# A change to a kernel

A Trainium2 kernel in raw Bass. Each change is traced through the code before it is run; then its result is given, and at the end why.

## The inputs

From the reference program:

~~~python
kernel_name = 'mk_macaron_d1_jaxref_r8_658e68'
_drawn_inputs = setup_inputs
def setup_inputs(seed: int=0):
    np.random.seed(seed)
    _w = jnp.asarray
    def _L0_attn_setup():
        import jax, jax.numpy as jnp
        import numpy as np
        D_MODEL = 128
        N_HEADS = 16
        HEAD_DIM = D_MODEL // N_HEADS
        SCALE = HEAD_DIM ** (-0.5)
        def apply_rotary(x):
            seq_len = x.shape[-2]
            freqs = 10000.0 ** (jnp.arange(0, HEAD_DIM, 2.0, dtype=jnp.float32) / HEAD_DIM)
            t = jnp.arange(seq_len, dtype=jnp.float32)
            angles = t[:, None] * freqs[None, :]
            sin = jnp.sin(angles)[None, None]
            cos = jnp.cos(angles)[None, None]
            x1, x2 = (x[..., ::2], x[..., 1::2])
            return jnp.concatenate([x1 * cos - x2 * sin, x2 * cos + x1 * sin], axis=-1)
        key = jax.random.key(seed)
        ks = jax.random.split(key, 5)
        B, T = (2, 256)
        std = D_MODEL ** (-0.5)
        return {'x': jax.random.normal(ks[0], (B, T, D_MODEL), dtype=jnp.float32), 'qkv_w': jax.random.normal(ks[1], (D_MODEL, 3 * D_MODEL), dtype=jnp.float32) * std, 'qkv_b': jnp.zeros((3 * D_MODEL,), dtype=jnp.float32), 'out_w': jax.random.normal(ks[2], (D_MODEL, D_MODEL), dtype=jnp.float32) * std, 'out_b': jnp.zeros((D_MODEL,), dtype=jnp.float32)}
    _L0_attn_in = _L0_attn_setup()
    def _L0_ffn_setup():
        import jax, jax.numpy as jnp
        import numpy as np
        B, T, C = (4, 256, 128)
        E, F, K = (8, 256, 2)
        key = jax.random.key(seed)
        k0, k1, k2, k3 = jax.random.split(key, 4)
        s = lambda d: 1.0 / np.sqrt(d)
        x = jax.random.normal(k0, (B, T, C), dtype=jnp.float32)
        Wr = jax.random.normal(k1, (E, C), dtype=jnp.float32) * s(C)
        W1 = jax.random.normal(k2, (E, 2 * F, C), dtype=jnp.float32) * s(C)
        W2 = jax.random.normal(k3, (E, C, F), dtype=jnp.float32) * s(F)
        return {'x': x, 'Wr': Wr, 'W1': W1, 'W2': W2}
    _L0_ffn_in = _L0_ffn_setup()
    _d = {'L0_attn_x': _L0_attn_in['x'], 'L0_attn_qkv_w': _L0_attn_in['qkv_w'], 'L0_attn_qkv_b': _L0_attn_in['qkv_b'], 'L0_attn_out_w': _L0_attn_in['out_w'], 'L0_attn_out_b': _L0_attn_in['out_b'], 'L0_ffn_Wr': _L0_ffn_in['Wr'], 'L0_ffn_W1': _L0_ffn_in['W1'], 'L0_ffn_W2': _L0_ffn_in['W2']}
    _x0 = _d['L0_attn_x']
    _d['L0_attn_x'] = jax.random.normal(jax.random.fold_in(jax.random.key(seed), 1), (4, 1024, 128), dtype=_x0.dtype)
    del _x0
    return _d
def setup_inputs(seed=0):
    import zlib
    import numpy as np
    out = dict(_drawn_inputs(seed))
    spreads = {'L0_attn_qkv_b': (0.0, 0.1), 'L0_attn_out_b': (0.0, 0.1)}
    factors = {}
    for name, (base, spread) in spreads.items():
        noise = np.random.default_rng([zlib.crc32(name.encode()), seed]).standard_normal(out[name].shape)
        drawn = base * np.exp(spread * noise) if base else spread * noise
        out[name] = jnp.asarray(drawn.astype(out[name].dtype))
    for name, factor in factors.items():
        out[name] = (out[name] * factor).astype(out[name].dtype)
    return out
~~~

## The kernel

This version passes the check below. Parts that the changes do not touch are left out, as marked.

~~~python
from contextlib import ExitStack
import numpy as np
import concourse.bass as bass
from concourse import mybir
F32 = mybir.dt.float32
BF16 = mybir.dt.bfloat16
F16 = mybir.dt.float16
U32 = mybir.dt.uint32
I32 = mybir.dt.int32
ALU = mybir.AluOpType
ACT = mybir.ActivationFunctionType
AX_X = mybir.AxisListType.X
P = 128
B, T, D = 4, 1024, 128
H, HD = 16, 8
E, F = 8, 256
N = B * T
EPS = 1e-5
BLK = 2 * F // P
X_SCALE = 2.0 ** 11
W_EXP = 14
TINY = 2.0 ** -99
SCALE = float(HD) ** -0.5
CH = 512
TPC = CH // P
NCH = N // CH
CPB = T // CH
NH = B * H
KB = T // P
PARTS = 3
K_PARTS = (0, 0, 0, 1, 1, 2)
Q_PARTS = (0, 1, 2, 0, 1, 0)
GROUPS = len(K_PARTS)
STACK = GROUPS * HD
ROWS = STACK + PARTS
HALF = 64
QUARTERS = 4
QW = T // QUARTERS
VW = 32
PIECE = H * CH // P
QSLOTS = 4
LAG = 2
PSLOTS = 8
HALVES = 2 * KB
MT_AT = 8
FIRST_MT_AT = 7
OUT_AT = 6
COPY_AT = 3
SCORE_BANKS = (0, 1, 2)
OUT_BANK = 7
MAX_BANK = 3
FIRST_PAIRS = 3
W_OPS = 5
NEWTON = 3
def at_least(eng, sem, count):
    if isinstance(count, int) and count <= 0:
        return
    eng.wait_ge(sem, count)
class Banks:
# ... lines 60 to 84 left out
    def back(last, n):
        return last and (last[0], last[1] - n, last[2])
BANKS = Banks()
class Order:
    def __init__(self, eng, sem):
        self.eng, self.sem, self.base, self.k = eng, sem, 0, 0
    def start(self, base):
        self.base, self.k = base, 0
    def mark(self, ins):
        self.k += 1
        ins.then_inc(self.sem, 1)
    def wait(self):
        self.eng.wait_ge(self.sem, self.base + self.k)
    def then(self, ins):
        self.mark(ins)
        self.wait()
def steps(eng, count, per, body):
    rounds = count // per
    for u in range(per):
        body(0, u)
    with eng.Fori(1, rounds - 1) as r:
        for u in range(per):
            body(r, u)
    for u in range(per):
        body(rounds - 1, u)
def build(nc, x_in, qkv_w, qkv_b, v_b, out_w, out_b, wr_t, w1_in, w2_t, cos_t, sin_t, out):
    q_stack = nc.dram_tensor("q_stack", (NH, STACK, T), BF16).ap()
    k_stack = nc.dram_tensor("k_stack", (NH, STACK, T), BF16).ap()
    rdens = nc.dram_tensor("rdens", (NCH, 2, H, QW), F32).ap()
    o_parts = nc.dram_tensor("o_parts", (NH, P, QW), F32).ap()
    with ExitStack() as ctx:
        def sb(name, shape, dt=F32):
            return ctx.enter_context(nc.sbuf_tensor(name, shape, dt))
        def sem(name):
            return ctx.enter_context(nc.semaphore(name))
        w1_scaled = sb("w1_scaled", [P, 2, BLK, D])
        row_max = sb("row_max", [P, E, BLK])
        row_pow = sb("row_pow", [P, E, BLK])
        w_scale = sb("w_scale", [P, E, BLK])
        unscale = sb("unscale", [P, E, BLK])
        w1_hi = sb("w1_hi", [P, E, 2 * F], F16)
        w1_lo = sb("w1_lo", [P, E, 2 * F], F16)
        w2 = sb("w2", [P, E, F // P, D])
# ... lines 128 to 138 left out
        X = sb("X", [P, N // P, D])
        V = sb("V", [P, B, H, KB, HD])
# ... lines 141 to 148 left out
        x_hi = sb("x_hi", [P, 2, CH], F16)
# ... lines 150 to 168 left out
        K_all = sb("K", [P, QSLOTS // 2, T], BF16)
        Q = [Q_all[u // 2 * HALF:(u // 2 + 1) * HALF, u % 2, :] for u in range(QSLOTS)]
        K = [K_all[u // 2 * HALF:(u // 2 + 1) * HALF, u % 2, :] for u in range(QSLOTS)]
        probs = sb("probs", [P, PSLOTS, T])
        w1_rows = [probs[:, e // 2, e % 2 * 2 * F:(e % 2 + 1) * 2 * F].rearrange("p (k d) -> p k d", k=BLK)
                   for e in range(E)]
        vh = sb("vh", [P, 2, KB, VW])
# ... lines 176 to 185 left out
        ps = ctx.enter_context(nc.psum_tensor("ps", [P, 8, 512], F32))
# ... lines 187 to 194 left out
        vpsum = ps[:, 7, :].rearrange("p (t h d) -> p t h d", t=TPC, h=H)
        score = [[ps[:, BANKS.key[u][i], :] for i in range(HALVES)] for u in range(QSLOTS)]
        maxps = [ps[:, MAX_BANK + 2 * s:MAX_BANK + 2 * s + 2, :] for s in range(2)]
        first_maxps = [ps[:, 2 * s:2 * s + 2, :] for s in range(FIRST_PAIRS)]
        mpsum = [ps[0:PARTS * KB, BANKS.row[u], 0:P // 2].bitcast(BF16) for u in range(QSLOTS)]
        opsum = [ps[:, BANKS.out[u], 0:QW] for u in range(QSLOTS)]
        expert_loaded = [sem(f"expert_loaded{e}") for e in range(E)]
        router_loaded = sem("router_loaded")
        w_loaded = sem("w_loaded")
        x_loaded = [sem("x_loaded0"), sem("x_loaded_rest")]
        consts_ready = sem("consts_ready")
        stacks_ready = sem("stacks_ready")
        pool_order = sem("pool_order")
        moments_order = sem("moments_order")
        rsqrt_order = sem("rsqrt_order")
        route_order = sem("route_order")
        xn_ready = sem("xn_ready")
        xT_in_psum = sem("xT_in_psum")
        xnT_ready = sem("xnT_ready")
        x_hi_ready = sem("x_hi_ready")
        x_lo_ready = sem("x_lo_ready")
        w_order = sem("w_order")
# ... lines 217 to 225 left out
        value_in_psum = sem("value_in_psum")
# ... lines 227 to 266 left out
        def alone(eng):
            eng.sem_inc(waits_passed, 1)
        block = ctx.enter_context(nc.Block())
        @block.sync
        def _(sp):
            def load_x(c0, c1, done):
                sp.dma_start(X[:, TPC * c0:TPC * c1, :],
                             x_in[CH * c0:CH * c1, :].rearrange("(t p) d -> p t d", p=P)).then_inc(done, 16)
            load_x(0, 1, x_loaded[0])
            sp.dma_start(wr[:], wr_t).then_inc(router_loaded, 16)
            for e in range(E):
                sp.dma_start(w1_rows[e], w1_in[e].rearrange("(k p) c -> p k c", p=P)).then_inc(expert_loaded[e], 16)
                sp.dma_start(w2[:, e, :, :], w2_t[:, e, :, :]).then_inc(expert_loaded[e], 16)
                if e == 0:
                    load_x(1, NCH, x_loaded[1])
            for where, weight in ((wqkv[:], qkv_w), (bqk[:], qkv_b), (bv[:], v_b.to_broadcast((P, D))), (wo[:], out_w),
                                  (bo[:], out_b.to_broadcast((P, D))), (cos[:], cos_t), (sin[:], sin_t)):
                sp.dma_start(where, weight).then_inc(w_loaded, 16)
            def store_parts(r, u):
                for w, stack, which in ((0, q_stack, Q_PARTS), (1, k_stack, K_PARTS)):
                    sp.wait_ge(lo_ready, 4 * r + 2 * u + w + 1)
                    for g, i in enumerate(which):
                        dst = stack[bass.ds(r * H, H), g * HD:(g + 1) * HD, u * CH:(u + 1) * CH]
                        sp.dma_start(dst, parts[:, w, i, :]).then_inc(stored[w], 16)
# ... lines 291 to 298 left out
            def load_head(r, u):
                n = QSLOTS * r + u
                at_least(sp, probs_used, KB * (n - QSLOTS + 1))
                for tile, stack in ((Q, q_stack), (K, k_stack)):
                    sp.dma_start(tile[u][0:STACK, :],
                                 stack[bass.ds(n, 1)].rearrange("n s t -> (n s) t")).then_inc(head_loaded[u], 16)
            def load_mrow(r, u):
                n = QSLOTS * r + u
                sp.wait_ge(mrow_ready, n + 1)
                sp.dma_start(Q[u][STACK:ROWS, :].rearrange("p (t c) -> p t c", t=KB),
                             mrow[:, u % 2, :]).then_inc(mrow_loaded[u], 16)
            def store_o(r, u):
                n = QSLOTS * r + u
                sp.wait_ge(ot_ready, n + 1)
                sp.dma_start(o_parts[bass.ds(n, 1)].rearrange("n p q -> (n p) q"), ot[:, u % 2, :]).then_inc(ot_stored[u % 2], 16)
            def later(r, u, by):
                return r + (u + by) // QSLOTS, (u + by) % QSLOTS
            sp.wait_ge(stacks_ready, 1)
            load_head(0, 0)
            load_head(0, 1)
# ... lines 319 to 323 left out
            def head(r, u, load=True, rows=True):
                if load:
                    load_head(*later(r, u, 3))
                if not (isinstance(r, int) and r == 0 and u == 0):
                    store_o(*later(r, u, -1))
                if rows:
                    load_mrow(*later(r, u, 1))
            def load_den(r, u):
                c = CPB * r + u
                at_least(sp, den_inverted, c)
                for a in range(2):
                    src = o_parts[bass.ds(r * H, H), VW * (2 * u + a) + HD, :].rearrange("h (s q) -> h s q", q=PIECE)
                    sp.dma_start(den[a * HALF:(a + 1) * HALF, :], src).then_inc(den_loaded, 16)
# ... lines 337 to 366 left out
            def store_out(c):
                sp.wait_ge(acc_done, E * (NCH + c + 1))
                row = c * CH
                sp.dma_start(out[bass.ds(row, CH), :].rearrange("(t p) d -> p t d", p=P),
                             X[:, bass.ds(c * TPC, TPC), :]).then_inc(out_stored, 16)
            load_att(0, 1)
            load_den(1, 0)
            def tail(r, u, att_ahead=True, den_ahead=True):
                if att_ahead:
                    load_att(r + 1, u)
                if den_ahead:
                    load_den(r + 1 + u, 1 - u)
                store_out(CPB * r + u)
# ... lines 380 to 388 left out
        def _(pool):
            seq = Order(pool, pool_order)
            seq.then(nc.gpsimd.memset(ident[:], 0.0))
            seq.then(nc.gpsimd.affine_select(out=ident[:], in_=ident[:], compare_op=ALU.not_equal, fill=1.0,
                                             base=0, pattern=[[-1, P]], channel_multiplier=1))
            for e in range(E):
                seq.then(nc.gpsimd.memset(expert_id[:, e:e + 1], float(e)))
            nc.gpsimd.tensor_copy(identb[:], ident[:]).then_inc(consts_ready, 1)
            seq.then(nc.gpsimd.memset(vh[:], 1.0))
            seq.then(nc.gpsimd.memset(K_all[32:HALF, :, :], 1.0))
            nc.gpsimd.memset(K_all[HALF + 32:P, :, :], 1.0).then_inc(stacks_ready, 1)
            pool.wait_ge(stacks_ready, 1)
            def split(r, u):
                for w in range(2):
                    z = 4 * r + 2 * u + w
                    pool.wait_ge(rot_ready, z + 1)
                    at_least(pool, mid_ready, z - 1)
                    nc.gpsimd.tensor_tensor(qf[:, w, :], rot[:, w, 0, :], rot[:, w, 1, :], ALU.add).then_inc(rot_sum, 1)
                    pool.wait_ge(rot_sum, z + 1)
                    pool.wait_ge(hi_ready, z + 1)
                    nc.gpsimd.tensor_tensor(rest[:, w, :], qf[:, w, :], parts[:, w, 0, :], ALU.subtract).then_inc(rest_ready, 1)
                    pool.wait_ge(rest_ready, z + 1)
                    pool.wait_ge(mid_ready, z + 1)
                    nc.gpsimd.tensor_tensor(parts[:, w, 2, :], rest[:, w, :], parts[:, w, 1, :], ALU.subtract).then_inc(lo_ready, 1)
            steps(pool, NCH, CPB, split)
            PER = 4
            order0 = seq.base + seq.k
            def max_parts(r, u):
                n = QSLOTS * r + u
                s = u % 2
                seq.start(PER * n + order0)
                pool.wait_ge(max_read, KB * (n + 1))
                at_least(pool, mT_in_psum, n - 1)
                alone(pool)
                seq.then(nc.gpsimd.tensor_scalar(negm[:, 0, :], mx[:, s, :], -1.0, None, ALU.mult))
                alone(pool)
                seq.then(nc.gpsimd.tensor_copy(mparts[:, s, 0, :], negm[:, 0, :]))
                seq.then(nc.gpsimd.tensor_tensor(negm[:, 1, :], negm[:, 0, :], mparts[:, s, 0, :], ALU.subtract))
                alone(pool)
                seq.then(nc.gpsimd.tensor_copy(mparts[:, s, 1, :], negm[:, 1, :]))
                nc.gpsimd.tensor_tensor(mparts[:, s, 2, :], negm[:, 1, :], mparts[:, s, 1, :], ALU.subtract).then_inc(mparts_ready, 1)
            def v_head(r, u):
                n = QSLOTS * r + u
                at_least(pool, probs_used, KB * (n - 1))
                alone(pool)
                nc.gpsimd.tensor_copy(vh[:, u % 2, :, 0:HD],
                                      V[:].rearrange("p b h k d -> p (b h) k d")[:, bass.ds(n, 1), :, :]
                                      .rearrange("p n k d -> p (n k) d")).then_inc(vh_ready, 1)
            pool.wait_ge(v_ready, NCH)
            pool.wait_ge(stacks_ready, 1)
            def head(r, u):
                max_parts(r, u)
                v_head(r, u)
            for u in range(QSLOTS):
                head(0, u)
            with pool.Fori(1, NH // QSLOTS - 1) as r:
                for u in range(QSLOTS):
                    head(r, u)
            for u in range(QSLOTS):
                head(NH // QSLOTS - 1, u)
        @block.scalar
        def _(sc):
            def xT_copy(p, k, bank=tpsum):
                sc.wait_ge(xT_in_psum, p + 1)
                at_least(sc, logits_in_psum, p - 1)
                nc.scalar.activation(xnT[:, k, :], bank, ACT.Copy).then_inc(xnT_ready, 1)
                at_least(sc, value_in_psum, 2 * E * (p - 1))
                nc.scalar.activation(x_hi[:, k, :], bank, ACT.Copy, scale=X_SCALE).then_inc(x_hi_ready, 1)
            def scale_rows(e):
                sc.wait_ge(w_order, W_OPS * (e + 1))
                sc.wait_ge(expert_loaded[e], 32)
                at_least(sc, wT_in_psum, e - 1)
                for k in range(BLK):
                    last = nc.scalar.activation(w1_scaled[:, e % 2, k, :], w1_rows[e][:, k, :], ACT.Copy,
                                                scale=w_scale[:, e, k:k + 1])
                last.then_inc(w_scaled, 1)
            def w_hi_part(e):
                sc.wait_ge(wT_in_psum, e + 1)
                nc.scalar.activation(w1_hi[:, e, :], wpsum[min(e, 1)], ACT.Copy).then_inc(w_hi_ready, 1)
            def x2T_copy(c):
                sc.wait_ge(x2T_in_psum, c + 1)
                at_least(sc, v_in_psum, c)
                nc.scalar.activation(x2T[:], tpsum, ACT.Copy).then_inc(x2T_ready, 1)
            def hi_part(c, w):
                sc.wait_ge(rot_sum, 2 * c + w + 1)
                at_least(sc, stored[w], 16 * GROUPS * c)
                nc.scalar.activation(parts[:, w, 0, :], qf[:, w, :], ACT.Copy).then_inc(hi_ready, 1)
            def mid_part(c, w):
                sc.wait_ge(rest_ready, 2 * c + w + 1)
                nc.scalar.activation(parts[:, w, 1, :], rest[:, w, :], ACT.Copy).then_inc(mid_ready, 1)
            def tanh_of_gap(p):
                sc.wait_ge(gap_ready, p + 1)
                nc.scalar.activation(tanh_gap[:], gap[:], ACT.Tanh, scale=0.5).then_inc(tanh_ready, 1)
            def ffn_chunk(p, k, more, back, weights):
                for e in range(E):
                    for j in range(2):
                        a = 2 * (E * p + e) + j
                        sc.wait_ge(gate_in_psum, a + 1)
                        at_least(sc, act_ready, a - 1)
                        nc.scalar.activation(sg[:, j, :], hid[2 * j], ACT.Silu,
                                             scale=unscale[:, e, 2 + j:3 + j]).then_inc(silu_done, 1)
                        if back is not None and e == 3 and j == 1:
                            x2T_copy(back)
# ... lines 492 to 507 left out
            def ffn(p0, with_qkv):
                def chunk(c, u, more=True, back=True, weights=False):
                    ffn_chunk(p0 + c, u, more, c - 1 if back and with_qkv else None, weights)
                chunk(0, 0, back=False, weights=with_qkv)
                chunk(1, 1)
                with sc.Fori(1, NCH // CPB - 1) as r:
                    for u in range(CPB):
                        chunk(CPB * r + u, u)
                chunk(NCH - 2, 0)
                chunk(NCH - 1, 1, more=False)
# ... lines 518 to 527 left out
            def mrow_copy(r, u, beside):
                n = QSLOTS * r + u
                sc.wait_ge(mT_in_psum, n + 1)
                if not (isinstance(r, int) and r == 0 and u < 2):
                    back = (u - 2) % QSLOTS
                    sc.wait_ge(mrow_loaded[back], 16 * (r + (1 if u >= 2 else 0)))
                nc.scalar.activation(mrow[:, u % 2, :], mpsum[beside], ACT.Copy).then_inc(mrow_ready, 1)
            def o_copy(r, u):
                n = QSLOTS * r + u
                sc.wait_ge(probs_used, KB * (n + 1))
                if not (isinstance(r, int) and r == 0 and u < 2):
                    sc.wait_ge(ot_stored[u % 2], 16 * (2 * r + u // 2))
                nc.scalar.activation(ot[:, u % 2, :], opsum[u], ACT.Copy).then_inc(ot_ready, 1)
# ... lines 541 to 567 left out
        def _(pe):
            def transposes(xs, bank=tpsum):
                for t in range(TPC):
                    last = nc.tensor.transpose(bank[:, t * P:(t + 1) * P], xs[:, t, :], ident[:])
                return last
            def x_transposes(p, k, rotated, bank=tpsum):
                pe.wait_ge(xn_ready, p + 1)
                at_least(pe, rot_ready, 2 * rotated)
                at_least(pe, x_lo_ready, p)
                transposes(xn[:, k, :, :], bank).then_inc(xT_in_psum, 1)
            def w_transposes(e):
                pe.wait_ge(w_scaled, e + 1)
                if e == 1:
                    pe.wait_ge(gap_ready, 1)
                if e > 1:
                    pe.wait_ge(w_lo_ready, e)
                for k in range(BLK):
                    last = nc.tensor.transpose(wpsum[min(e, 1)][:, k * P:(k + 1) * P], w1_scaled[:, e % 2, k, :], ident[:])
                last.then_inc(wT_in_psum, 1)
            def x2_transposes(c):
                pe.wait_ge(x2n_ready, c + 1)
                at_least(pe, rot_ready, 2 * c)
                transposes(x2n).then_inc(x2T_in_psum, 1)
# ... lines 591 to 599 left out
            def values(c):
                pe.wait_ge(rot_ready, 2 * c + 2)
                for t in range(TPC):
                    last = nc.tensor.matmul(mpsum_all[:, t * P:(t + 1) * P], x2T[:, t * P:(t + 1) * P], wqkv[:, 4, :],
                                            start=True, stop=True)
                last.then_inc(v_in_psum, 1)
            def router(p, k, valued, bank=rpsum):
                pe.wait_ge(xnT_ready, p + 1)
                at_least(pe, v_ready, valued)
                at_least(pe, gap_ready, p)
                if isinstance(p, int) and p == 1:
                    pe.wait_ge(w_lo_ready, E)
                for t in range(TPC):
                    last = nc.tensor.matmul(bank[:, t, :], xnT[:, k, t * P:(t + 1) * P], wr[:], start=True, stop=True)
                last.then_inc(logits_in_psum, 1)
            def expert_out(m, e):
                pe.wait_ge(act_ready, 2 * m + 2)
                at_least(pe, acc_done, m - 1)
                s = e % 2
                for t in range(TPC):
                    for j in range(2):
                        last = nc.tensor.matmul(ypsum[s][:, t, :], act[:, s, j, t * P:(t + 1) * P], w2[:, e, j, :],
                                                start=(j == 0), stop=(j == 1))
                last.then_inc(y_in_psum, 1)
            def out_projection(c, bank=tpsum):
                pe.wait_ge(attn_ready, c + 1)
                for t in range(TPC):
                    last = nc.tensor.matmul(bank[:, t * P:(t + 1) * P], attn[:, t * P:(t + 1) * P], wo[:], start=True, stop=True)
                last.then_inc(proj_in_psum, 1)
            def hidden(bank, e, at, k):
                for n, (w, x) in enumerate(((w1_hi, x_hi), (w1_hi, x_lo), (w1_lo, x_hi))):
                    last = nc.tensor.matmul(bank, w[:, e, at:at + P], x[:, k, :], start=(n == 0), stop=(n == 2))
                return last
            def ffn_chunk(p, k, first, more, back, proj, loads):
                done = 0 if back is None else back + 1
                for e in range(E):
                    m = E * p + e
                    if e == 0:
                        pe.wait_ge(x_lo_ready, p + 1)
                    if loads:
                        pe.wait_ge(expert_loaded[e], 32)
                        pe.wait_ge(w_lo_ready, e + 1)
                    for j in range(2):
                        a = 2 * m + j
                        at_least(pe, silu_done, a - 1)
                        hidden(hid[2 * j], e, F + j * P, k).then_inc(gate_in_psum, 1)
                        at_least(pe, act_ready, a - 1)
                        hidden(hid[2 * j + 1], e, j * P, k).then_inc(value_in_psum, 1)
                        if loads and e < E - 1 and j == 0:
                            w_transposes(e + 1)
                        if back is not None and e == 3 and j == 1:
                            x2_transposes(back)
                    if not (first and e == 0):
                        expert_out(m - 1, (e - 1) % E)
                    if proj is not None and e == 2:
                        out_projection(proj)
                    if back is not None:
                        if e == 3:
                            q_or_k(back, 0)
# ... lines 659 to 666 left out
            def ffn(p0, attended):
                def chunk(c, u, first=False, more=True, loads=False):
                    back = None if attended or first else c - 1
                    ffn_chunk(p0 + c, u, first, more, back, c + 1 if attended and more else None, loads)
                if not attended:
                    w_transposes(0)
                    x_transposes(p0, 0, 0)
                    router(p0, 0, 0)
                chunk(0, 0, first=True, loads=not attended)
                if not attended:
                    pe.wait_ge(w_loaded, 16 * 7)
                chunk(1, 1)
                with pe.Fori(1, NCH // CPB - 1) as r:
                    for u in range(CPB):
                        chunk(CPB * r + u, u)
                chunk(NCH - 2, 0)
                chunk(NCH - 1, 1, more=False)
                expert_out(E * (p0 + NCH) - 1, E - 1)
# ... lines 685 to 687 left out
            def first_max_scores(t):
                at_least(pe, max_read, t - FIRST_PAIRS + 1)
                for j in range(2):
                    last = nc.tensor.matmul(first_maxps[t % FIRST_PAIRS][:, j, :], Q[0][0:STACK, t * P:(t + 1) * P],
                                            K[0][0:STACK, j * CH:(j + 1) * CH], start=True, stop=True)
                last.then_inc(max_in_psum, 1)
# ... lines 694 to 706 left out
            def operands(r, u):
                pe.wait_ge(head_loaded[u], 32 * (r + 1))
# ... lines 709 to 717 left out
            def bank_free(n, last):
                what, dn, i = last
                if what == "key":
                    at_least(pe, probs_ready, HALVES * (n + dn) + i + 1)
                elif what == "row":
                    pe.wait_ge(mrow_ready, n + dn + 2)
                else:
                    at_least(pe, ot_ready, n + dn + 1)
            def max_transpose(r, u, beside, first=False):
                n = QSLOTS * r + u
                pe.wait_ge(mparts_ready, n + 1)
                if not first:
                    bank_free(n - 1, BANKS.row_user[beside])
                nc.tensor.transpose(mpsum[beside], mparts[:, u % 2, :, :].rearrange("p i t -> p (i t)"),
                                    identb[:]).then_inc(mT_in_psum, 1)
# ... lines 733 to 798 left out
        def _(dve):
            moment, rsqrt = Order(dve, moments_order), Order(dve, rsqrt_order)
            picks, weights = Order(dve, route_order), Order(dve, w_order)
            MOMENT_OPS = 2 * TPC
            RSQRT_OPS = 4 + 3 * NEWTON
            ROUTE_OPS = 2 * TPC + 6
            def tile_of(c, t):
                return bass.ds(c * TPC + t, 1)
            def flat(c, t):
                return X[:, tile_of(c, t), :].rearrange("p a d -> p (a d)")
            def moments(i, c, kind):
                moment.start(i * MOMENT_OPS)
                alone(dve)
                for t in range(TPC):
                    moment.mark(nc.vector.bn_stats(stats[:, kind, t, :], flat(c, t)))
                moment.wait()
                alone(dve)
                for t in range(TPC):
                    moment.mark(nc.vector.bn_aggr(mv[:, kind, t, :], stats[:, kind, t, :]))
                moment.wait()
            def inverse_std(i, first, last):
                rsqrt.start(i * RSQRT_OPS)
                v, h, y, w = (x[:, first:last + 1, :] for x in (var, half_var, rstd, tmp))
                rsqrt.then(nc.vector.tensor_scalar(v, mv[:, first:last + 1, :, 1], EPS, None, ALU.add))
                rsqrt.mark(nc.vector.tensor_scalar(h, v, -0.5, None, ALU.mult))
                rsqrt.then(nc.vector.tensor_scalar(w.bitcast(I32), v.bitcast(I32), 1, None, ALU.arith_shift_right))
                rsqrt.then(nc.vector.tensor_scalar(y.bitcast(I32), w.bitcast(I32), -1.0, float(0x5F3759DF),
                                                   ALU.mult, ALU.add))
                for _ in range(NEWTON):
                    rsqrt.then(nc.vector.tensor_tensor(w, y, y, ALU.mult))
                    rsqrt.then(nc.vector.tensor_tensor(w, w, h, ALU.mult))
                    rsqrt.then(nc.vector.scalar_tensor_tensor(out=y, in0=w, scalar=1.5, in1=y, op0=ALU.add, op1=ALU.mult))
                assert rsqrt.k == RSQRT_OPS, (rsqrt.k, RSQRT_OPS)
            def norm_apply(c, kind, to, ready):
                for t in range(TPC):
                    last = nc.vector.tensor_scalar(to[:, t, :], flat(c, t), mv[:, kind, t, 0:1], rstd[:, kind, t:t + 1],
                                                   ALU.subtract, ALU.mult)
                last.then_inc(ready, 1)
            def norm1(c, p, k):
                at_least(dve, xT_in_psum, p - 1)
                norm_apply(c, 0, xn[:, k, :, :], xn_ready)
            def norm2(c):
                at_least(dve, x2T_in_psum, c)
                norm_apply(c, 1, x2n, x2n_ready)
            def x_lo_part(p, k, bank=tpsum):
                dve.wait_ge(x_hi_ready, p + 1)
                at_least(dve, value_in_psum, 2 * E * (p - 1))
                nc.vector.scalar_tensor_tensor(out=x_lo[:, k, :], in0=bank, scalar=X_SCALE, in1=x_hi[:, k, :],
                                               op0=ALU.mult, op1=ALU.subtract).then_inc(x_lo_ready, 1)
            def row_scales(e):
                weights.start(e * W_OPS)
                dve.wait_ge(expert_loaded[e], 32)
                weights.then(nc.vector.tensor_reduce(row_max[:, e, :], w1_rows[e], AX_X, ALU.max,
                                                     apply_absolute_value=True))
                weights.then(nc.vector.tensor_scalar(row_max[:, e, :], row_max[:, e, :], TINY, None, ALU.max))
                weights.then(nc.vector.tensor_scalar(row_pow[:, e, :].bitcast(I32), row_max[:, e, :].bitcast(I32),
                                                     0x7F800000, None, ALU.bitwise_and))
                weights.then(nc.vector.tensor_scalar(w_scale[:, e, :].bitcast(I32), row_pow[:, e, :].bitcast(I32), -1.0,
                                                     float((2 * 127 + W_EXP) << 23), ALU.mult, ALU.add))
                weights.then(nc.vector.tensor_scalar(unscale[:, e, :], row_pow[:, e, :], 2.0 ** -W_EXP / X_SCALE, None,
                                                     ALU.mult))
                assert weights.k == W_OPS, (weights.k, W_OPS)
            def w_lo_part(e):
                dve.wait_ge(w_hi_ready, e + 1)
                nc.vector.tensor_tensor(w1_lo[:, e, :], wpsum[min(e, 1)], w1_hi[:, e, :], ALU.subtract).then_inc(w_lo_ready, 1)
            def find_top(p, bank=rpsum):
                picks.start(p * ROUTE_OPS)
                dve.wait_ge(logits_in_psum, p + 1)
                picks.then(nc.vector.tensor_copy(logits[:], bank))
                alone(dve)
                for t in range(TPC):
                    picks.mark(nc.vector.max(top[:, t, :], logits[:, t, :]))
                picks.wait()
                nc.vector.tensor_tensor(gap[:], top[:, :, 0], top[:, :, 1], ALU.subtract).then_inc(gap_ready, 1)
                alone(dve)
                for t in range(TPC):
                    picks.mark(nc.vector.max_index(top_id[:, t, :], top[:, t, :], logits[:, t, :]))
                picks.wait()
                picks.mark(nc.vector.tensor_copy(top_idf[:], top_id[:, :, 0:2].rearrange("p t i -> p i t")))
            def route(p, k):
                picks.start(p * ROUTE_OPS)
                picks.k = 2 * TPC + 2
                dve.wait_ge(tanh_ready, p + 1)
                picks.mark(nc.vector.tensor_scalar(wt[:, 0, :], tanh_gap[:], 0.25, 0.25, ALU.mult, ALU.add))
                picks.then(nc.vector.tensor_scalar(wt[:, 1, :], tanh_gap[:], -0.25, 0.25, ALU.mult, ALU.add))
                each = (P, 2, TPC, E)
                picks.then(nc.vector.tensor_tensor(pick[:], expert_id[:].unsqueeze(1).unsqueeze(1).to_broadcast(each),
                                                   top_idf[:].unsqueeze(3).to_broadcast(each), ALU.is_equal))
                picks.then(nc.vector.tensor_tensor(pick[:], pick[:], wt[:].unsqueeze(3).to_broadcast(each), ALU.mult))
                assert picks.k == ROUTE_OPS, (picks.k, ROUTE_OPS)
                nc.vector.tensor_tensor(rw[:, k, :, :], pick[:, 0, :, :], pick[:, 1, :, :], ALU.add).then_inc(route_ready, 1)
                dve.wait_ge(route_ready, p + 1)
            def gated(f, e, weights=False):
                for j in range(2):
                    m = E * f + e
                    a = 2 * m + j
                    dve.wait_ge(value_in_psum, a + 1)
                    dve.wait_ge(silu_done, a + 1)
                    at_least(dve, y_in_psum, m - 1)
                    nc.vector.scalar_tensor_tensor(out=act[:, e % 2, j, :], in0=hid[2 * j + 1],
                                                   scalar=unscale[:, e, j:j + 1], in1=sg[:, j, :],
                                                   op0=ALU.mult, op1=ALU.mult).then_inc(act_ready, 1)
                    if weights and j == 0:
                        w_lo_part(e + 1)
            def accumulate(m, e, c, k):
                dve.wait_ge(y_in_psum, m + 1)
                at_least(dve, acc_done, m)
                for t in range(TPC):
                    xt = X[:, tile_of(c, t), :].rearrange("p a d -> p (a d)")
                    last = nc.vector.scalar_tensor_tensor(out=xt, in0=ypsum[e % 2][:, t, :], scalar=rw[:, k, t, e:e + 1],
                                                          in1=xt, op0=ALU.mult, op1=ALU.add)
                last.then_inc(acc_done, 1)
            def invert_denominator(c):
                dve.wait_ge(den_loaded, 32 * (c + 1))
                at_least(dve, rden_stored, 16 * c)
                alone(dve)
                nc.vector.reciprocal(rden_thin[:], den[:]).then_inc(den_inverted, 1)
            def norm_attention(r, u):
                c = CPB * r + u
                dve.wait_ge(att_loaded[u], 64 * (r + 1))
                at_least(dve, proj_in_psum, c)
                nc.vector.tensor_tensor(attn[:], att[:, u, :], rden[:, u, :], ALU.mult).then_inc(attn_ready, 1)
            def add_attention(c, bank=tpsum):
                dve.wait_ge(proj_in_psum, c + 1)
                xs = X[:, bass.ds(c * TPC, TPC), :].rearrange("p t d -> p (t d)")
                nc.vector.tensor_tensor(xs, bank, xs, ALU.add).then_inc(add_order, 1)
                dve.wait_ge(add_order, c + 1)
            def rotate(c, u, w):
                z = 2 * c + w
                dve.wait_ge(qk_in_psum, z + 1)
                at_least(dve, rot_sum, z - 1)
                at = slice(u * CH, (u + 1) * CH)
                for i, (bank, table) in enumerate(((mpsum_all, cos), (tpsum, sin))):
                    last = nc.vector.scalar_tensor_tensor(out=rot[:, w, i, :], in0=bank,
                                                          scalar=bqk[:, 2 * w + i:2 * w + i + 1],
                                                          in1=table[:, at], op0=ALU.add, op1=ALU.mult)
                last.then_inc(rot_ready, 1)
            def keep_values(c, b, u):
                dve.wait_ge(v_in_psum, c + 1)
                for t in range(TPC):
                    v_at = V[:, bass.ds(b, 1), :, u * TPC + t, :].rearrange("p b h d -> p (b h) d")
                    last = nc.vector.tensor_tensor(v_at, vpsum[:, t, :, :], bv[:].rearrange("p (h d) -> p h d", h=H),
                                                   ALU.add)
                last.then_inc(v_ready, 1)
            def add_bias(c):
                for t in range(TPC):
                    last = nc.vector.tensor_tensor(flat(c, t), flat(c, t), bo[:], ALU.add)
                last.then_inc(bias_added, 1)
            def ffn_chunk(p0, r, u, first=False, more=True, route_now=True, ahead=True):
                c = CPB * r + u
                p, k = p0 + c, u
                attended = p0 > 0
                back = not attended and not first
                rb, ub = (r, 0) if u else (r - 1, 1)
                for e in range(E):
                    gated(p, e, weights=first and not attended and e < E - 1)
                    if first and not attended and e < E - 3:
                        row_scales(e + 3)
                    if back and e == 2:
                        norm2(c - 1)
                    if attended and more and e == 4:
                        norm1(c + 1, p + 1, 1 - k)
                    if e > 0:
                        accumulate(E * p + e - 1, e - 1, c, k)
                    elif not first:
                        accumulate(E * p - 1, E - 1, c - 1, 1 - k)
                    if e == 0 and route_now:
                        route(p, k)
                    if not attended:
                        if e == 0 and first:
                            moments(1, 1, 0)
                        if e == 0 and back:
                            dve.wait_ge(acc_done, E * p)
                            moments(2 * c + 1 if more else 2 * c, c - 1, 1)
                        if e == 1:
                            inverse_std(c + 1, 0 if more else 1, 1 if back else 0)
                        if e == 3 and more:
                            norm1(c + 1, p + 1, 1 - k)
                        if e == 3 and back:
                            rotate(c - 1, ub, 0)
                        if e == 4 and back:
                            rotate(c - 1, ub, 1)
                            add_bias(c - 1)
# ... lines 982 to 990 left out
                            moments(2 * NCH + 1 + c, c + 1, 0)
                        if e == 3:
                            inverse_std(NCH + 3 + c, 0, 0)
                    if e == 6 and more:
                        x_lo_part(p + 1, 1 - k)
                        if not attended and ahead:
                            moments(2 * c + 2, c + 2, 0)
                    if e == 7 and more:
                        find_top(p + 1)
            def ffn(p0):
                rounds = NCH // CPB
                ffn_chunk(p0, 0, 0, first=True, route_now=False)
                if p0 == 0:
                    dve.wait_ge(w_loaded, 16 * 7)
                ffn_chunk(p0, 0, 1)
                with dve.Fori(1, rounds - 1) as r:
                    for u in range(CPB):
                        ffn_chunk(p0, r, u)
                ffn_chunk(p0, rounds - 1, 0, ahead=False)
                ffn_chunk(p0, rounds - 1, 1, more=False, ahead=False)
                accumulate(E * (p0 + NCH) - 1, E - 1, NCH - 1, 1)
            dve.wait_ge(x_loaded[0], 16)
            dve.wait_ge(consts_ready, 1)
            moments(0, 0, 0)
            row_scales(0)
            inverse_std(0, 0, 0)
            norm1(0, 0, 0)
            w_lo_part(0)
            x_lo_part(0, 0)
            row_scales(1)
            find_top(0)
            route(0, 0)
            row_scales(2)
            dve.wait_ge(x_loaded[1], 16)
            ffn(0)
            last_chunk = NCH - 1
            dve.wait_ge(acc_done, E * NCH)
            moments(2 * NCH - 1, last_chunk, 1)
            inverse_std(NCH + 1, 1, 1)
            norm2(last_chunk)
            def tile_max(n, u, t, pair):
                dve.wait_ge(max_in_psum, KB * n + t + 1)
                nc.vector.tensor_reduce(mx[:, u % 2, t:t + 1], pair.rearrange("p a b -> p (a b)"), AX_X,
                                        ALU.max).then_inc(max_read, 1)
            for t in range(KB):
                if t == FIRST_PAIRS + 1:
# ... lines 1037 to 1043 left out
            def head_max(r, u):
                n = QSLOTS * r + u
                at_least(dve, mparts_ready, n - 1)
                for t in range(KB):
                    tile_max(n, u, t, maxps[t % 2])
# ... lines 1049 to 1067 left out
_IN = ["x_in", "qkv_w", "qkv_b", "v_b", "out_w", "out_b", "wr_t", "w1_in", "w2_t", "cos_t", "sin_t"]
def rotary_tables():
# ... lines 1070 to 1073 left out
    cos_t = np.tile(np.concatenate([c, c]), (H, 1))
    sin_t = np.tile(np.concatenate([-s, s]), (H, 1))
    assert cos_t.shape == (H * 2 * half, T)
    return np.ascontiguousarray(cos_t), np.ascontiguousarray(sin_t)
def kernel(L0_attn_x, L0_attn_qkv_w, L0_attn_qkv_b, L0_attn_out_w, L0_attn_out_b, L0_ffn_Wr, L0_ffn_W1, L0_ffn_W2):
# ... lines 1079 to 1102 left out
    args = [nc.dram_tensor(name, arrays[name].shape, F32, kind="ExternalInput").ap() for name in _IN]
    out = nc.dram_tensor("out", (N, D), F32, kind="ExternalOutput").ap()
# ... lines 1105 to 1108 left out
~~~

## The check

Each version is built for the chip and then run in the instruction-level simulator with its race detector on. The run must end, and the outputs must be finite and agree with the reference within bounds. A version can fail by a data race, a semaphore race, a deadlock, NaN or inf, wrong values, a read of memory that it has not written, or a refusal by the build. The simulator fills memory that was never written with NaN and refuses most reads of bytes that still belong to an earlier tile.

## Change 1, to the kernel above

~~~diff
--- before.py
+++ after.py
@@ -50,7 +50,8 @@
 OUT_BANK = 7
 MAX_BANK = 3
 FIRST_PAIRS = 3
-W_OPS = 5
+W_GROUPS = ((0, 1), (1, 2), (2, 4), (4, 6), (6, 8))
+W_DONE = [sum(4 + b - a for a, b in W_GROUPS if a <= e) for e in range(E)]
 NEWTON = 3
 def at_least(eng, sem, count):
     if isinstance(count, int) and count <= 0:
@@ -198,10 +199,11 @@
         first_maxps = [ps[:, 2 * s:2 * s + 2, :] for s in range(FIRST_PAIRS)]
         mpsum = [ps[0:PARTS * KB, BANKS.row[u], 0:P // 2].bitcast(BF16) for u in range(QSLOTS)]
         opsum = [ps[:, BANKS.out[u], 0:QW] for u in range(QSLOTS)]
-        expert_loaded = [sem(f"expert_loaded{e}") for e in range(E)]
+        rows_loaded = [sem(f"rows_loaded{e}") for e in range(E)]
+        w2_loaded = [sem(f"w2_loaded{e}") for e in range(E)]
         router_loaded = sem("router_loaded")
         w_loaded = sem("w_loaded")
-        x_loaded = [sem("x_loaded0"), sem("x_loaded_rest")]
+        x_loaded = [sem("x_loaded0"), sem("x_loaded1"), sem("x_loaded_rest")]
         consts_ready = sem("consts_ready")
         stacks_ready = sem("stacks_ready")
         pool_order = sem("pool_order")
@@ -272,13 +274,21 @@
             def load_x(c0, c1, done):
                 sp.dma_start(X[:, TPC * c0:TPC * c1, :],
                              x_in[CH * c0:CH * c1, :].rearrange("(t p) d -> p t d", p=P)).then_inc(done, 16)
+            def load_rows(e):
+                sp.dma_start(w1_rows[e], w1_in[e].rearrange("(k p) c -> p k c", p=P)).then_inc(rows_loaded[e], 16)
+            def load_w2(e):
+                sp.dma_start(w2[:, e, :, :], w2_t[:, e, :, :]).then_inc(w2_loaded[e], 16)
             load_x(0, 1, x_loaded[0])
+            load_rows(0)
             sp.dma_start(wr[:], wr_t).then_inc(router_loaded, 16)
+            load_rows(1)
+            load_x(1, 2, x_loaded[1])
+            load_rows(2)
             for e in range(E):
-                sp.dma_start(w1_rows[e], w1_in[e].rearrange("(k p) c -> p k c", p=P)).then_inc(expert_loaded[e], 16)
-                sp.dma_start(w2[:, e, :, :], w2_t[:, e, :, :]).then_inc(expert_loaded[e], 16)
-                if e == 0:
-                    load_x(1, NCH, x_loaded[1])
+                load_w2(e)
+                if e + 3 < E:
+                    load_rows(e + 3)
+            load_x(2, NCH, x_loaded[2])
             for where, weight in ((wqkv[:], qkv_w), (bqk[:], qkv_b), (bv[:], v_b.to_broadcast((P, D))), (wo[:], out_w),
                                   (bo[:], out_b.to_broadcast((P, D))), (cos[:], cos_t), (sin[:], sin_t)):
                 sp.dma_start(where, weight).then_inc(w_loaded, 16)
@@ -394,10 +404,6 @@
             for e in range(E):
                 seq.then(nc.gpsimd.memset(expert_id[:, e:e + 1], float(e)))
             nc.gpsimd.tensor_copy(identb[:], ident[:]).then_inc(consts_ready, 1)
-            seq.then(nc.gpsimd.memset(vh[:], 1.0))
-            seq.then(nc.gpsimd.memset(K_all[32:HALF, :, :], 1.0))
-            nc.gpsimd.memset(K_all[HALF + 32:P, :, :], 1.0).then_inc(stacks_ready, 1)
-            pool.wait_ge(stacks_ready, 1)
             def split(r, u):
                 for w in range(2):
                     z = 4 * r + 2 * u + w
@@ -410,7 +416,17 @@
                     pool.wait_ge(rest_ready, z + 1)
                     pool.wait_ge(mid_ready, z + 1)
                     nc.gpsimd.tensor_tensor(parts[:, w, 2, :], rest[:, w, :], parts[:, w, 1, :], ALU.subtract).then_inc(lo_ready, 1)
-            steps(pool, NCH, CPB, split)
+            for u in range(CPB):
+                split(0, u)
+            seq.then(nc.gpsimd.memset(vh[:], 1.0))
+            seq.then(nc.gpsimd.memset(K_all[32:HALF, :, :], 1.0))
+            nc.gpsimd.memset(K_all[HALF + 32:P, :, :], 1.0).then_inc(stacks_ready, 1)
+            pool.wait_ge(stacks_ready, 1)
+            with pool.Fori(1, NCH // CPB - 1) as r:
+                for u in range(CPB):
+                    split(r, u)
+            for u in range(CPB):
+                split(NCH // CPB - 1, u)
             PER = 4
             order0 = seq.base + seq.k
             def max_parts(r, u):
@@ -450,13 +466,13 @@
         def _(sc):
             def xT_copy(p, k, bank=tpsum):
                 sc.wait_ge(xT_in_psum, p + 1)
+                at_least(sc, value_in_psum, 2 * E * (p - 1))
+                nc.scalar.activation(x_hi[:, k, :], bank, ACT.Copy, scale=X_SCALE).then_inc(x_hi_ready, 1)
                 at_least(sc, logits_in_psum, p - 1)
                 nc.scalar.activation(xnT[:, k, :], bank, ACT.Copy).then_inc(xnT_ready, 1)
-                at_least(sc, value_in_psum, 2 * E * (p - 1))
-                nc.scalar.activation(x_hi[:, k, :], bank, ACT.Copy, scale=X_SCALE).then_inc(x_hi_ready, 1)
             def scale_rows(e):
-                sc.wait_ge(w_order, W_OPS * (e + 1))
-                sc.wait_ge(expert_loaded[e], 32)
+                sc.wait_ge(w_order, W_DONE[e])
+                sc.wait_ge(rows_loaded[e], 16)
                 at_least(sc, wT_in_psum, e - 1)
                 for k in range(BLK):
                     last = nc.scalar.activation(w1_scaled[:, e % 2, k, :], w1_rows[e][:, k, :], ACT.Copy,
@@ -637,7 +653,6 @@
                     if e == 0:
                         pe.wait_ge(x_lo_ready, p + 1)
                     if loads:
-                        pe.wait_ge(expert_loaded[e], 32)
                         pe.wait_ge(w_lo_ready, e + 1)
                     for j in range(2):
                         a = 2 * m + j
@@ -649,6 +664,8 @@
                             w_transposes(e + 1)
                         if back is not None and e == 3 and j == 1:
                             x2_transposes(back)
+                    if loads and e > 0:
+                        pe.wait_ge(w2_loaded[e - 1], 16)
                     if not (first and e == 0):
                         expert_out(m - 1, (e - 1) % E)
                     if proj is not None and e == 2:
@@ -674,6 +691,7 @@
                     router(p0, 0, 0)
                 chunk(0, 0, first=True, loads=not attended)
                 if not attended:
+                    pe.wait_ge(w2_loaded[E - 1], 16)
                     pe.wait_ge(w_loaded, 16 * 7)
                 chunk(1, 1)
                 with pe.Fori(1, NCH // CPB - 1) as r:
@@ -845,19 +863,22 @@
                 at_least(dve, value_in_psum, 2 * E * (p - 1))
                 nc.vector.scalar_tensor_tensor(out=x_lo[:, k, :], in0=bank, scalar=X_SCALE, in1=x_hi[:, k, :],
                                                op0=ALU.mult, op1=ALU.subtract).then_inc(x_lo_ready, 1)
-            def row_scales(e):
-                weights.start(e * W_OPS)
-                dve.wait_ge(expert_loaded[e], 32)
-                weights.then(nc.vector.tensor_reduce(row_max[:, e, :], w1_rows[e], AX_X, ALU.max,
-                                                     apply_absolute_value=True))
-                weights.then(nc.vector.tensor_scalar(row_max[:, e, :], row_max[:, e, :], TINY, None, ALU.max))
-                weights.then(nc.vector.tensor_scalar(row_pow[:, e, :].bitcast(I32), row_max[:, e, :].bitcast(I32),
+            def row_scales(e0, e1):
+                weights.start(W_DONE[e0 - 1] if e0 else 0)
+                some = slice(e0, e1)
+                for e in range(e0, e1):
+                    dve.wait_ge(rows_loaded[e], 16)
+                    weights.mark(nc.vector.tensor_reduce(row_max[:, e, :], w1_rows[e], AX_X, ALU.max,
+                                                         apply_absolute_value=True))
+                weights.wait()
+                weights.then(nc.vector.tensor_scalar(row_max[:, some, :], row_max[:, some, :], TINY, None, ALU.max))
+                weights.then(nc.vector.tensor_scalar(row_pow[:, some, :].bitcast(I32), row_max[:, some, :].bitcast(I32),
                                                      0x7F800000, None, ALU.bitwise_and))
-                weights.then(nc.vector.tensor_scalar(w_scale[:, e, :].bitcast(I32), row_pow[:, e, :].bitcast(I32), -1.0,
+                weights.then(nc.vector.tensor_scalar(w_scale[:, some, :].bitcast(I32), row_pow[:, some, :].bitcast(I32), -1.0,
                                                      float((2 * 127 + W_EXP) << 23), ALU.mult, ALU.add))
-                weights.then(nc.vector.tensor_scalar(unscale[:, e, :], row_pow[:, e, :], 2.0 ** -W_EXP / X_SCALE, None,
+                weights.then(nc.vector.tensor_scalar(unscale[:, some, :], row_pow[:, some, :], 2.0 ** -W_EXP / X_SCALE, None,
                                                      ALU.mult))
-                assert weights.k == W_OPS, (weights.k, W_OPS)
+                assert weights.base + weights.k == W_DONE[e0], (weights.base, weights.k)
             def w_lo_part(e):
                 dve.wait_ge(w_hi_ready, e + 1)
                 nc.vector.tensor_tensor(w1_lo[:, e, :], wpsum[min(e, 1)], w1_hi[:, e, :], ALU.subtract).then_inc(w_lo_ready, 1)
@@ -952,8 +973,8 @@
                 rb, ub = (r, 0) if u else (r - 1, 1)
                 for e in range(E):
                     gated(p, e, weights=first and not attended and e < E - 1)
-                    if first and not attended and e < E - 3:
-                        row_scales(e + 3)
+                    if first and not attended and e in (0, 3):
+                        row_scales(*W_GROUPS[3 if e == 0 else 4])
                     if back and e == 2:
                         norm2(c - 1)
                     if attended and more and e == 4:
@@ -965,14 +986,15 @@
                     if e == 0 and route_now:
                         route(p, k)
                     if not attended:
-                        if e == 0 and first:
+                        if e == 1 and first:
+                            dve.wait_ge(x_loaded[1], 16)
                             moments(1, 1, 0)
                         if e == 0 and back:
                             dve.wait_ge(acc_done, E * p)
                             moments(2 * c + 1 if more else 2 * c, c - 1, 1)
-                        if e == 1:
+                        if e == (2 if first else 1):
                             inverse_std(c + 1, 0 if more else 1, 1 if back else 0)
-                        if e == 3 and more:
+                        if e == (4 if first else 3) and more:
                             norm1(c + 1, p + 1, 1 - k)
                         if e == 3 and back:
                             rotate(c - 1, ub, 0)
@@ -994,6 +1016,8 @@
                     if e == 6 and more:
                         x_lo_part(p + 1, 1 - k)
                         if not attended and ahead:
+                            if first:
+                                dve.wait_ge(x_loaded[2], 16)
                             moments(2 * c + 2, c + 2, 0)
                     if e == 7 and more:
                         find_top(p + 1)
@@ -1012,16 +1036,15 @@
             dve.wait_ge(x_loaded[0], 16)
             dve.wait_ge(consts_ready, 1)
             moments(0, 0, 0)
-            row_scales(0)
+            row_scales(*W_GROUPS[0])
             inverse_std(0, 0, 0)
             norm1(0, 0, 0)
             w_lo_part(0)
+            row_scales(*W_GROUPS[1])
             x_lo_part(0, 0)
-            row_scales(1)
+            row_scales(*W_GROUPS[2])
             find_top(0)
             route(0, 0)
-            row_scales(2)
-            dve.wait_ge(x_loaded[1], 16)
             ffn(0)
             last_chunk = NCH - 1
             dve.wait_ge(acc_done, E * NCH)
~~~

### Trace

1. The hunks in order:
   - `W_OPS` becomes `W_GROUPS` and `W_DONE`, the cumulative counts of `w_order`.
   - `expert_loaded` splits into `rows_loaded` and `w2_loaded`. `x_loaded` grows to three semaphores.
   - The SP loads are reordered, and X chunks 2 to 7 come last.
   - Pool moves the `vh` and `K_all` memsets behind `split(0, u)` and opens `steps` by hand.
   - `xT_copy` swaps its two activations: `x_hi` first, `xnT` second.
   - `scale_rows` uses the new counts.
   - PE waits for `w2_loaded` before `expert_out`.
   - `row_scales` works on a range of experts.
   - In the first chunk, `moments(1,1,0)` moves to e=1, `inverse_std` to e=2 and `norm1` to e=4.
   - The DVE start-up sequence is reordered.

2. Do the counts agree? The groups add 5, 5, 6, 6 and 6, so `W_DONE` = 5, 10, 16, 16, 22, 22, 28, 28. `row_scales(2,4)` starts at `W_DONE[1]`=10. Two marks give 12 and are waited for, then four `then` calls reach 16. The later groups go 16 to 22 and 22 to 28. The assert compares 5, 10, 16, 22, 28 and holds each time. ScalarE waits only for group ends, which come after the `unscale` write.

3. Can ScalarE wait for a scale that DVE makes too late?
   - Before, row 3 came after `gated(0)`, row 4 after `gated(1)`, and row 7 after `gated(4)`.
   - Now rows 2 and 3 come before `find_top(0)`, rows 4 and 5 after `gated(0)`, and rows 6 and 7 after `gated(3)`.
   - Row 6 keeps its place and all others move earlier.
   - `row_scales` waits only for loads, and SP issues those without waiting for an engine. The hidden ScalarE order gains no later producer.

4. Who covers each load?
   - Every `tensor_reduce` follows `rows_loaded[e]`, and ScalarE waits for it too.
   - `hidden` reads `w1_hi` and `w1_lo` behind `w_lo_ready`.
   - In the first chunk, `expert_out(0)` at e=1 follows `w2_loaded[0]`, and `expert_out(6)` at e=7 follows `w2_loaded[6]`. `expert_out(7)` runs in chunk 1, after `pe.wait_ge(w2_loaded[E - 1], 16)`.
   - X chunk 1 is read first by `moments(1,1,0)`, behind `x_loaded[1]`. Chunk 2 is read at e=6, behind `x_loaded[2]`. Each semaphore has one DMA, so 16 means landed.

5. Does the delayed first `norm1` close a cycle? DVE now does `gated(4)`, `accumulate(3)`, then `norm1(1,1,1)`. PE's `x_transposes` call is in left-out lines of `ffn_chunk`. The attended path already has `norm1` after `gated(4)`. In `expert_out(m - 1, ...)` at PE e=4, result 3 needs nothing from that norm. In steady chunks the transpose's `rot_ready` count depends on a rotation at DVE e=4, so the printed lines give no sign of a transpose demanded before PE's e=4 hidden products. No cycle is shown.

6. First-chunk statistics: `moments(1)` keeps base 8, ahead of `moments(2)` with base 16. `inverse_std(1)` at e=2 follows the `moment.wait()` at e=1. `norm1` at e=4 reads `mv` and `rstd`. The next overwrite of `mv` at e=6 follows `x_lo_part(1)`, whose `x_hi_ready` wait descends from `xn_ready`=2. The values are held long enough.

7. Pool: `seq` still reaches 12 marks, ten for the constants and one each for `vh` and the first K memset, so `order0` is unchanged. `split` uses other semaphores. SP loads K heads only after `sp.wait_ge(stacks_ready, 1)`, and Pool waits for the same before `max_parts` and `v_head`. K rows 48 to 50 are filled with ones before use, and the head load rewrites rows 32 to 47 afterwards. Any aliases in left-out lines 176 to 185 cannot be judged.

8. `xT_copy` at p=0, the first trip. The new ScalarE stream is `x_hi` from `bank`, incrementing `x_hi_ready` to 1, then `xnT` from the same `bank`. DVE's `x_lo_part(0, 0)` has `dve.wait_ge(x_hi_ready, p + 1)` and reads `in0=bank`. Does anything make that read wait for the `xnT` read? Its other wait is for `value_in_psum`, which is skipped at p=0 because the count is negative. `xnT_ready` is waited for only by PE's `router`. Before the change the `x_hi` activation stood second in ScalarE's strict FIFO, so `x_hi_ready` came after both reads of the bank. Now it comes after the first only.

9. A middle trip, p=4: ScalarE waits for `value_in_psum` 48, then reads for `x_hi`. The `logits_in_psum` wait of 3 has long passed, so the `xnT` activation starts at once. DVE is released by `x_hi_ready`=5 and reads the same 512 columns on 128 partitions. The last trip, p=15, has the same shape. The start-up could delay DVE by `row_scales(1,2)`, but from p=1 on only DVE's own backlog separates the reads, and that is not an order.

10. Is that harmful? Both accesses are reads, so no bytes change and the values as a program computes them stay right. The Trainium skill's PSUM page nevertheless states that a ScalarE read and a VectorE read of one bank and quadrant at once raise a collision, and that the readers mostly get wrong data. Its rule is to guard by bank and quadrant. Whether the race detector counts two reads is not shown by the code.

11. Could the late `xnT` read also meet a write to the bank? PE's next write to `tpsum` (x2 transposes, projection or next x transposes) follows `router(p)` in program order, which waits for `xnT_ready` p+1. `w_transposes(1)` waits for `gap_ready` 1, which descends from the same router. No write overlaps it. `xnT[k]` reuse keeps its `logits_in_psum` wait and `x_hi[k]` keeps its `value_in_psum` wait.

12. Weighing: counts, loads, weights, statistics and memsets all close on printed waits. One ordering is lost: `x_lo_part` on VectorE and the `xnT` activation on ScalarE read the same PSUM bank with no wait between them, every chunk. It is a bank conflict by the chip's rule, though a detector that looks only at writes would let it through. The forecast is a data race of the bank-conflict kind, with a pass as the close alternative.

Verdict before the run: it fails with a data race (chance of passing: 48 in 100).

### Result

The version failed with a data race.

~~~text
PsumBankConflict: PSUM bank conflict (core 0): DVE READ(ps) and the earlier Activation READ(ps) both use PSUM bank 6, partitions 0-31, and nothing orders them: the earlier instruction is Activation instruction #7 and engine DVE is only synchronized with Activation instructions through #6.
Prior Instruction I-1064 : ACT Activation out=[dt.float32@xnT_set:[[1024, 128], [1, 512]]] in=[dt.float32@ps_set+3072:[[4096, 128], [1, 512]], 0, 1, 0] func=ActivationFunctionType.Copy  update:S[xnT_ready]++1
Current Instruction I-7777 : DVE TensorScalarPtr wait:S[x_hi_ready]>=1 out=[dt.float16@x_lo_set:[[1024, 128], [1, 512]]] in=[dt.float32@ps_set+3072:[[4096, 128], [1, 512]], 2048, dt.float16@x_hi_set:[[1024, 128], [1, 512]]] op0=AluOpType.mult reverse0=False op1=AluOpType.subtract reverse1=False apply_transpose=False is_tensor_scalar_addr=False is_scalar_tensor_tensor=True is_tensor_tensor_scan=False negate_second_output=False  update:S[x_lo_ready]++1
~~~

## Trying a fix

Step 8 names this fault. The message's x_lo_part waits for x_hi_ready>=1, which covers Activation only through #6; instruction #7 is the xnT copy reading the same bank 6. The DVE read must also wait for xnT_ready p + 1, on every trip.

~~~diff
--- before.py
+++ after.py
@@ -861,4 +861,5 @@
             def x_lo_part(p, k, bank=tpsum):
                 dve.wait_ge(x_hi_ready, p + 1)
+                dve.wait_ge(xnT_ready, p + 1)
                 at_least(dve, value_in_psum, 2 * E * (p - 1))
                 nc.vector.scalar_tensor_tensor(out=x_lo[:, k, :], in0=bank, scalar=X_SCALE, in1=x_hi[:, k, :],
~~~

Activation number p of xnT raises xnT_ready to p + 1, so both ScalarE reads end before x_lo_part reads the bank, while x_hi stays first. The copy needs only logits_in_psum p - 1, from router p - 2, so no new cycle shows. The next increment follows a transpose that waits for x_lo_ready. A second fault could lie in the moved Pool memsets or in left-out first-chunk placements; a pass is more likely. Chance of passing: 84 in 100.

The patched version passed the check.

The run confirms the wait in the simulator; no chip ran it. It cures the fault, giving up only the unsafe chance for `x_lo_part` to start before the `xnT` read ends. "The copy needs only logits_in_psum p - 1" is false: it also waits for `xT_in_psum` p + 1 and follows the `x_hi` activation with its `value_in_psum` wait. "On every trip" rests on left-out lines: the message shows p=0.

## Why change 1 failed

The deciding rule comes from the Trainium skill's PSUM page and the message: two engines may not access one bank and quadrant unordered, reads against reads included. Before the change, ScalarE's strict FIFO put `x_hi_ready` behind both reads. On a chip, overlapping reads raise `PSUM_COLLISION` and mostly return wrong data, so a chip can be harmed. Whether the two reads overlap in a given execution depends on timing (not run).

The trace in hindsight. The forecast was right, and by the right cause: step 8 found the missing order, and step 10 found the read-against-read rule. Step 3 is false where it says "Row 6 keeps its place and all others move earlier": row 0 also keeps its place, between `moments(0, 0, 0)` and `inverse_std(0, 0, 0)`. Step 1 is false where it says that X chunks 2 to 7 come last: `load_x(2, NCH, x_loaded[2])` comes after the row and `w2` loads, but the seven `w_loaded` loads follow it. The result settles step 10's doubt: the detector does count two reads. The patched version, which differs only by the added wait, clears steps 5 and 7 for the simulator; step 5 leaned on left-out lines of `ffn_chunk`, and step 7 left aliases open. It keeps the late `xnT` read, so its pass also supports step 11 there, which leaned on left-out lines too. Steps 9 and 12 claim the missing order for every later chunk, which the printed lines do not show: the place of `xT_copy` in ScalarE's `ffn_chunk` is left out, and a `silu_done` wait in `gated` could order DVE behind the `xnT` read there. The message shows the fault at p=0 only.

To carry over. When accesses to one PSUM bank and quadrant on an engine are reordered around the increment that releases another engine's access there, check that the other engine's waits still cover the last of them, by that increment or by another; two unordered reads on different engines conflict too.
